# Filler matmuls on the tensor engine across the layernorms, the output projection tail and the end of the attention loop

A Trainium2 kernel in raw Bass, reviewed for correctness before it was run.

## The reference

~~~python
import numpy as np
import jax
import jax.numpy as jnp
def _softmax(x, axis=-1):
    return jax.nn.softmax(x, axis=axis)
def _gelu(x):
    return jax.nn.gelu(x, approximate=True)
def _silu(x):
    return jax.nn.silu(x)
def _sigmoid(x):
    return jax.nn.sigmoid(x)
def _layernorm(x, axis=-1, eps=1e-05):
    m = jnp.mean(x, axis=axis, keepdims=True)
    v = jnp.var(x, axis=axis, keepdims=True)
    return (x - m) / jnp.sqrt(v + eps)
def _scatter_add(tgt, idx, src, axis=0):
    return tgt.at[idx].add(src)
def _segment_sum(src, seg, n):
    return jax.ops.segment_sum(src, seg, n)
kernel_name = 'mk_seq_preln_d2_jaxref_r8_5be24e'
def setup_inputs(seed: int=0):
    np.random.seed(seed)
    _w = jnp.asarray
    def _L0_attn_setup():
        import jax, jax.numpy as jnp
        import numpy as np
        H = 128
        P = 64
        G = 8
        N = 128
        CS = 128
        K = 4
        DIM = 512
        INTER = H * P
        CONV_DIM = INTER + 2 * G * N
        EPS = 1e-05
        def segment_sum(x):
            T = x.shape[-1]
            x = jnp.repeat(x[..., None], T, axis=-1)
            x = jnp.where(jnp.tril(jnp.ones((T, T), dtype=bool), -1), x, 0.0)
            s = jnp.cumsum(x, axis=-2)
            return jnp.where(jnp.tril(jnp.ones((T, T), dtype=bool), 0), s, -jnp.inf)
        key = jax.random.key(seed)
        ks = jax.random.split(key, 8)
        Bz, L = (1, 256)
        return {'hidden_states': jax.random.normal(ks[0], (Bz, L, DIM), jnp.float32), 'in_proj_w': jax.random.normal(ks[1], (INTER + CONV_DIM + H, DIM), jnp.float32) * 0.02, 'conv_w': jax.random.normal(ks[2], (CONV_DIM, 1, K), jnp.float32) * 0.2, 'conv_b': jnp.zeros((CONV_DIM,), jnp.float32), 'dt_bias': jnp.log(jnp.exp(jnp.linspace(0.001, 0.1, H)) - 1.0).astype(jnp.float32), 'A_log': jnp.log(jax.random.uniform(ks[3], (H,), jnp.float32, 1.0, 16.0)), 'D': jnp.ones((H,), jnp.float32), 'norm_w': jnp.ones((INTER,), jnp.float32), 'out_proj_w': jax.random.normal(ks[4], (DIM, INTER), jnp.float32) * 0.02}
    _L0_attn_in = _L0_attn_setup()
    def _L0_ffn_setup():
        import jax, jax.numpy as jnp
        import numpy as np
        DIM = 512
        INTER = 1792
        SPARSITY = 32
        RANK = 16
        key = jax.random.key(seed)
        ks = jax.random.split(key, 5)
        B, T = (32, 1)
        x = jax.random.normal(ks[0], (B, T, DIM), dtype=jnp.float32)
        c1_w = jax.random.normal(ks[1], (RANK, DIM), dtype=jnp.float32) * (1.0 / np.sqrt(DIM))
        c2_w = jax.random.normal(ks[2], (INTER, RANK), dtype=jnp.float32) * (1.0 / np.sqrt(RANK))
        w1 = jax.random.normal(ks[3], (INTER, DIM), dtype=jnp.float32) * (1.0 / np.sqrt(DIM))
        w2t = jax.random.normal(ks[4], (INTER, DIM), dtype=jnp.float32) * (1.0 / np.sqrt(INTER))
        return {'x': x, 'c1_w': c1_w, 'c2_w': c2_w, 'w1': w1, 'w2t': w2t}
    _L0_ffn_in = _L0_ffn_setup()
    def _L1_attn_setup():
        import jax, jax.numpy as jnp
        import numpy as np
        B, S, H = (1, 256, 512)
        NH = 32
        Q_LORA, KV_LORA = (192, 64)
        QK_NOPE, QK_ROPE = (128, 64)
        Q_HEAD = QK_NOPE + QK_ROPE
        V_HEAD = 128
        key = jax.random.key(seed)
        ks = jax.random.split(key, 12)
        def lin(k, out_d, in_d):
            s = 1.0 / np.sqrt(in_d)
            return jax.random.uniform(k, (out_d, in_d), jnp.float32, -s, s)
        return {'hidden_size': jax.random.normal(ks[0], (B, S, H), jnp.float32), 'Wq_c': lin(ks[1], Q_LORA, H), 'bq_c': jnp.zeros((Q_LORA,), jnp.float32), 'Wq_up': lin(ks[2], NH * Q_HEAD, Q_LORA), 'bq_up': jnp.zeros((NH * Q_HEAD,), jnp.float32), 'Wkv_c': lin(ks[3], KV_LORA + QK_ROPE, H), 'bkv_c': jnp.zeros((KV_LORA + QK_ROPE,), jnp.float32), 'Wkv_up': lin(ks[4], NH * (QK_NOPE + V_HEAD), KV_LORA), 'bkv_up': jnp.zeros((NH * (QK_NOPE + V_HEAD),), jnp.float32), 'Wo': lin(ks[5], H, V_HEAD), 'bo': jnp.zeros((H,), jnp.float32)}
    _L1_attn_in = _L1_attn_setup()
    def _L1_ffn_setup():
        import jax, jax.numpy as jnp
        import numpy as np
        IN_F = 512
        OUT_F = 512
        N_CLUSTERS = 64
        THRESHOLD = 0.01
        TEMPERATURE = 0.1
        BATCH, SEQ = (4, 256)
        key = jax.random.key(seed)
        k1, k2, k3, k4, k5 = jax.random.split(key, 5)
        s = 1.0 / np.sqrt(IN_F)
        return {'input': jax.random.normal(k1, (BATCH, SEQ, IN_F), dtype=jnp.float32), 'weight': jax.random.normal(k2, (OUT_F, IN_F), dtype=jnp.float32) * s, 'bias': jax.random.uniform(k3, (OUT_F,), dtype=jnp.float32, minval=-s, maxval=s), 'centroids': jax.random.normal(k4, (N_CLUSTERS, IN_F), dtype=jnp.float32) * s, 'assignments': jax.random.randint(k5, (OUT_F,), 0, N_CLUSTERS, dtype=jnp.int32)}
    _L1_ffn_in = _L1_ffn_setup()
    _d = {'L0_attn_hidden_states': _L0_attn_in['hidden_states'], 'L0_attn_in_proj_w': _L0_attn_in['in_proj_w'], 'L0_attn_conv_w': _L0_attn_in['conv_w'], 'L0_attn_conv_b': _L0_attn_in['conv_b'], 'L0_attn_dt_bias': _L0_attn_in['dt_bias'], 'L0_attn_A_log': _L0_attn_in['A_log'], 'L0_attn_D': _L0_attn_in['D'], 'L0_attn_norm_w': _L0_attn_in['norm_w'], 'L0_attn_out_proj_w': _L0_attn_in['out_proj_w'], 'L0_ffn_c1_w': _L0_ffn_in['c1_w'], 'L0_ffn_c2_w': _L0_ffn_in['c2_w'], 'L0_ffn_w1': _L0_ffn_in['w1'], 'L0_ffn_w2t': _L0_ffn_in['w2t'], 'L1_attn_Wq_c': _L1_attn_in['Wq_c'], 'L1_attn_bq_c': _L1_attn_in['bq_c'], 'L1_attn_Wq_up': _L1_attn_in['Wq_up'], 'L1_attn_bq_up': _L1_attn_in['bq_up'], 'L1_attn_Wkv_c': _L1_attn_in['Wkv_c'], 'L1_attn_bkv_c': _L1_attn_in['bkv_c'], 'L1_attn_Wkv_up': _L1_attn_in['Wkv_up'], 'L1_attn_bkv_up': _L1_attn_in['bkv_up'], 'L1_attn_Wo': _L1_attn_in['Wo'], 'L1_attn_bo': _L1_attn_in['bo'], 'L1_ffn_weight': _L1_ffn_in['weight'], 'L1_ffn_bias': _L1_ffn_in['bias'], 'L1_ffn_centroids': _L1_ffn_in['centroids'], 'L1_ffn_assignments': _L1_ffn_in['assignments']}
    _x0 = _d['L0_attn_hidden_states']
    _d['L0_attn_hidden_states'] = jax.random.normal(jax.random.fold_in(jax.random.key(seed), 1), (4, 256, 512), dtype=_x0.dtype)
    del _x0
    return _d
def reference(L0_attn_hidden_states, L0_attn_in_proj_w, L0_attn_conv_w, L0_attn_conv_b, L0_attn_dt_bias, L0_attn_A_log, L0_attn_D, L0_attn_norm_w, L0_attn_out_proj_w, L0_ffn_c1_w, L0_ffn_c2_w, L0_ffn_w1, L0_ffn_w2t, L1_attn_Wq_c, L1_attn_bq_c, L1_attn_Wq_up, L1_attn_bq_up, L1_attn_Wkv_c, L1_attn_bkv_c, L1_attn_Wkv_up, L1_attn_bkv_up, L1_attn_Wo, L1_attn_bo, L1_ffn_weight, L1_ffn_bias, L1_ffn_centroids, L1_ffn_assignments):
    def _L0_attn_ref(hidden_states, in_proj_w, conv_w, conv_b, dt_bias, A_log, D, norm_w, out_proj_w):
        import jax, jax.numpy as jnp
        import numpy as np
        H = 128
        P = 64
        G = 8
        N = 128
        CS = 128
        K = 4
        DIM = 512
        INTER = H * P
        CONV_DIM = INTER + 2 * G * N
        EPS = 1e-05
        def segment_sum(x):
            T = x.shape[-1]
            x = jnp.repeat(x[..., None], T, axis=-1)
            x = jnp.where(jnp.tril(jnp.ones((T, T), dtype=bool), -1), x, 0.0)
            s = jnp.cumsum(x, axis=-2)
            return jnp.where(jnp.tril(jnp.ones((T, T), dtype=bool), 0), s, -jnp.inf)
        Bz, L, _ = hidden_states.shape
        proj = hidden_states @ in_proj_w.T
        gate = proj[..., :INTER]
        hBC = proj[..., INTER:INTER + CONV_DIM]
        dt = proj[..., INTER + CONV_DIM:]
        xc = jnp.transpose(hBC, (0, 2, 1))
        xc = jax.lax.conv_general_dilated(xc, conv_w, (1,), [(K - 1, 0)], dimension_numbers=('NCH', 'OIH', 'NCH'), feature_group_count=CONV_DIM) + conv_b[None, :, None]
        hBC = jax.nn.silu(jnp.transpose(xc, (0, 2, 1)))
        x = hBC[..., :INTER].reshape(Bz, L, H, P)
        Bm = hBC[..., INTER:INTER + G * N].reshape(Bz, L, G, N)
        Cm = hBC[..., INTER + G * N:].reshape(Bz, L, G, N)
        Bm = jnp.repeat(Bm, H // G, axis=2)
        Cm = jnp.repeat(Cm, H // G, axis=2)
        dt = jax.nn.softplus(dt + dt_bias)
        A = -jnp.exp(A_log)
        D_residual = D[None, None, :, None] * x
        A_dt = A[None, None, :] * dt
        x_dt = x * dt[..., None]
        Cn = L // CS
        Ac = jnp.transpose(A_dt.reshape(Bz, Cn, CS, H), (0, 3, 1, 2))
        xch = x_dt.reshape(Bz, Cn, CS, H, P)
        Bch = Bm.reshape(Bz, Cn, CS, H, N)
        Cch = Cm.reshape(Bz, Cn, CS, H, N)
        A_cumsum = jnp.cumsum(Ac, axis=-1)
        Lmat = jnp.exp(segment_sum(Ac))
        Gm = jnp.einsum('bclhn,bcshn->bclsh', Cch, Bch)
        M = Gm * jnp.transpose(Lmat, (0, 2, 3, 4, 1))
        Y_diag = jnp.einsum('bclsh,bcshp->bclhp', M, xch)
        decay_states = jnp.exp(A_cumsum[..., -1:] - A_cumsum)
        B_decay = Bch * jnp.transpose(decay_states, (0, 2, 3, 1))[..., None]
        states = jnp.einsum('bclhn,bclhp->bchpn', B_decay, xch)
        states_cat = jnp.concatenate([jnp.zeros_like(states[:, :1]), states], axis=1)
        A_last = jnp.pad(A_cumsum[..., -1], ((0, 0), (0, 0), (1, 0)))
        decay_chunk = jnp.exp(segment_sum(A_last))
        new_states = jnp.einsum('bhij,bjhpn->bihpn', decay_chunk, states_cat)
        states = new_states[:, :-1]
        state_decay = jnp.transpose(jnp.exp(A_cumsum), (0, 2, 3, 1))
        Y_off = jnp.einsum('bclhn,bchpn->bclhp', Cch, states) * state_decay[..., None]
        y = (Y_diag + Y_off).reshape(Bz, L, H, P) + D_residual
        y = y.reshape(Bz, L, INTER)
        var = jnp.mean(jnp.square(y), axis=-1, keepdims=True)
        y = y * jax.lax.rsqrt(var + EPS) * norm_w
        y = y * jax.nn.silu(gate)
        return y @ out_proj_w.T
    def _L0_ffn_ref(x, c1_w, c2_w, w1, w2t):
        import jax, jax.numpy as jnp
        import numpy as np
        DIM = 512
        INTER = 1792
        SPARSITY = 32
        RANK = 16
        B, T, M = x.shape
        xf = x.reshape(B * T, M)
        inter = xf @ c1_w.T @ c2_w.T
        n_blocks = INTER // SPARSITY
        blk = inter.reshape(B * T, n_blocks, SPARSITY)
        idx = jnp.argmax(blk, axis=-1) + jnp.arange(0, INTER, SPARSITY)
        w1_g = w1[idx]
        w2_g = w2t[idx]
        h = jax.nn.relu(jnp.einsum('bkm,bm->bk', w1_g, xf))
        out = jnp.einsum('bk,bkm->bm', h, w2_g)
        return out.reshape(B, T, M)
    def _L1_attn_ref(hidden_size, Wq_c, bq_c, Wq_up, bq_up, Wkv_c, bkv_c, Wkv_up, bkv_up, Wo, bo):
        import jax, jax.numpy as jnp
        import numpy as np
        B, S, H = (1, 256, 512)
        NH = 32
        Q_LORA, KV_LORA = (192, 64)
        QK_NOPE, QK_ROPE = (128, 64)
        Q_HEAD = QK_NOPE + QK_ROPE
        V_HEAD = 128
        b, s, _ = hidden_size.shape
        q_c = hidden_size @ Wq_c.T + bq_c
        q = (q_c @ Wq_up.T + bq_up).reshape(b, s, NH, Q_HEAD).transpose(0, 2, 1, 3)
        kv = hidden_size @ Wkv_c.T + bkv_c
        kv_nope, kv_rope = (kv[..., :KV_LORA], kv[..., KV_LORA:])
        kvu = (kv_nope @ Wkv_up.T + bkv_up).reshape(b, s, NH, QK_NOPE + V_HEAD).transpose(0, 2, 1, 3)
        k_nope, v = (kvu[..., :QK_NOPE], kvu[..., QK_NOPE:])
        k_rope = jnp.broadcast_to(kv_rope[:, None, :, :], (b, NH, s, QK_ROPE))
        k = jnp.concatenate([k_nope, k_rope], axis=-1)
        scores = jnp.einsum('bhqd,bhkd->bhqk', q, k) / np.sqrt(Q_HEAD)
        attn = jax.nn.softmax(scores, axis=-1)
        o = jnp.einsum('bhqk,bhkv->bhqv', attn, v)
        out = jnp.einsum('bhsv,Hv->bsH', o, Wo) + bo
        return out
    def _L1_ffn_ref(input, weight, bias, centroids, assignments):
        import jax, jax.numpy as jnp
        import numpy as np
        IN_F = 512
        OUT_F = 512
        N_CLUSTERS = 64
        THRESHOLD = 0.01
        TEMPERATURE = 0.1
        BATCH, SEQ = (4, 256)
        shape = input.shape
        x = input.reshape(-1, shape[-1])
        dots = jax.nn.softmax(x @ centroids.T / TEMPERATURE, axis=-1)
        hits = dots > THRESHOLD
        query_sel = jnp.any(hits, axis=1)
        cluster_sel = jnp.any(hits, axis=0)
        row_sel = cluster_sel[assignments]
        dense = x @ weight.T + bias
        out = jnp.where(query_sel[:, None] & row_sel[None, :], dense, jnp.zeros((), dense.dtype))
        return out.reshape(*shape[:-1], -1)
    x = L0_attn_hidden_states
    x = x + _L0_attn_ref(_layernorm(x, axis=-1), L0_attn_in_proj_w, L0_attn_conv_w, L0_attn_conv_b, L0_attn_dt_bias, L0_attn_A_log, L0_attn_D, L0_attn_norm_w, L0_attn_out_proj_w)
    x = x + _L0_ffn_ref(_layernorm(x, axis=-1), L0_ffn_c1_w, L0_ffn_c2_w, L0_ffn_w1, L0_ffn_w2t)
    x = x + _L1_attn_ref(_layernorm(x, axis=-1), L1_attn_Wq_c, L1_attn_bq_c, L1_attn_Wq_up, L1_attn_bq_up, L1_attn_Wkv_c, L1_attn_bkv_c, L1_attn_Wkv_up, L1_attn_bkv_up, L1_attn_Wo, L1_attn_bo)
    x = x + _L1_ffn_ref(_layernorm(x, axis=-1), L1_ffn_weight, L1_ffn_bias, L1_ffn_centroids, L1_ffn_assignments)
    return x
_drawn_inputs = setup_inputs
def setup_inputs(seed=0):
    import zlib
    import numpy as np
    out = dict(_drawn_inputs(seed))
    spreads = {'L0_attn_conv_b': (0.0, 0.1),
     'L0_attn_D': (1.0, 0.2),
     'L0_attn_norm_w': (1.0, 0.2),
     'L1_attn_bq_c': (0.0, 0.8),
     'L1_attn_bq_up': (0.0, 0.8),
     'L1_attn_bkv_c': (0.0, 0.1),
     'L1_attn_bkv_up': (0.0, 0.1),
     'L1_attn_bo': (0.0, 0.1)}
    factors = {'L0_attn_dt_bias': 8.0,
     'L0_attn_A_log': 8.0,
     'L1_attn_Wq_c': 3.913,
     'L1_attn_Wq_up': 3.587,
     'L1_ffn_bias': 3.752}
    for name, (base, spread) in spreads.items():
        noise = np.random.default_rng([zlib.crc32(name.encode()), seed]).standard_normal(out[name].shape)
        drawn = base * np.exp(spread * noise) if base else spread * noise
        out[name] = jnp.asarray(drawn.astype(out[name].dtype))
    for name, factor in factors.items():
        out[name] = (out[name] * factor).astype(out[name].dtype)
    return out
~~~

## The kernel before

This version passed the check below.

Parts that the change does not touch are left out, as marked.

~~~python
from contextlib import ExitStack
import concourse.bass as bass
from concourse import mybir
ALU = mybir.AluOpType
ACT = mybir.ActivationFunctionType
F32 = mybir.dt.float32
BF16 = mybir.dt.bfloat16
F32R = mybir.dt.float32r
I32 = mybir.dt.int32
AX_X = mybir.AxisListType.X
P = 128
D = 512
KD = D // P
TOK = 1024
NB, SEQ = 4, 256
CH = 128
NU = TOK // CH
HALF = TOK // 2
H0, HP, G0, NST = 128, 64, 8, 128
INTER0 = H0 * HP
TPG = INTER0 // G0 // P
NT = G0 * TPG
PPG = TPG // 2
BPG = TPG + 1
NBLK = G0 * BPG
EPS = 1e-5
F1, SP1 = 1792, 32
FT1 = F1 // P
QF = F1 // 4
NF = 2 * FT1
RANK = 16
NH, QL, KVL, DN, DR, DV = 32, 192, 64, 128, 64, 128
NPAIR = NH // 2
NV = 2 * NB * NPAIR
QROWS = QL - P + 1
QB = QL - P
NC = 64
A, B, C, E, Y0, Y1, T, S = range(8)
XB, GB, LB, YB = 0, 2, 4, 6
BCAT = 4
QUERY_AT = {2: (0, 2), 3: (0, 3), 4: (1, 0), 5: (1, 1), 7: (1, 2)}
QUERY_AT.update({2 * NB * i + v: (i + (v > 1), j) for i in range(1, NPAIR) for v, j in ((1, 3), (3, 0), (5, 1), (7, 2))
                 if i + (v > 1) < NPAIR})
WO_TO = ((A, C, E, T), (Y0, Y1, T, S))
# ... lines 45 to 51 left out
def bass_layers(nc, d, out):
    with ExitStack() as ctx:
        def sb(name, shape, dt=F32):
            return ctx.enter_context(nc.sbuf_tensor(name, shape, dt))
        def sem(name):
            return ctx.enter_context(nc.semaphore(name))
        PS = ctx.enter_context(nc.psum_tensor("PS", [P, 8, 512], F32))
# ... lines 59 to 68 left out
        cst = sb("cst", [P, 4 * P + SP1 + 8])
        identF, causal, onesD, ones = (cst[:, n * P:(n + 1) * P] for n in range(4))
        rev = cst[:, 4 * P:4 * P + SP1]
        epsc = cst[:, 4 * P + SP1:4 * P + SP1 + 1]
        identB = sb("identB", [P, P], BF16)
        ARW = 25960
# ... lines 75 to 99 left out
        GT = r(2, TOK + HALF)
# ... lines 101 to 126 left out
        LNW = r.at
# ... lines 128 to 153 left out
        HW = QL + 1 + KVL
# ... lines 155 to 206 left out
        s = {n: sem("s_" + n) for n in (
            "cst_in x_in0 x_in1 first_in prm_in x1 ln_h ln_l w_in whi wlo wo_in wohi wolo zhi zlo x2 x3 x4 x4p ln_mean ln_m ln_mw ln_rc ln_rw ln_xc ln_sq ln_var ln_sd ln_xn link "
            "dt_ps dt_v dt_set dt_abs dt_e dt_A dt_dt dt_T logs scr rows0 rows1 sq_set "
            "bc_ps x_ps g_ps T_ps fromend Y_ps G_ps o_ps c_x c_bc th_x th_bc th_g fall exps "
            "sqd ssz ssq conv_x conv_bc xs bcs sgd xdt used yv zd z_last gtm oacc prm f0_ps f0_sd f0_rc rows_w ol_ps ol_x ol_m tap dt_sb "
            "f_in c2_in c1_set c2_r c1_ps t1h t1 in_ps mx eq eqT_ps eqT first_ps mT w_f0 w_f1 h_ps hs hs_h hs_l fw1h fw1l fw2h fw2l f_out "
            "a_in qc_ps qc qc_h qc_l w_h0 w_h1 w_v0 w_v1 qb qb_ps cb_ps cb cb_h cb_l q_ps qp ql s_ps nmx p_e p_n pT_ps pT pv_ps oT oT_l wvh wvl wv_ps bvs wo_ps "
# ... lines 214 to 234 left out
        FREED = {"act": "sqd", "dve": "used yv", "pool": "ssq zlo"}
        decay = nc.dram_tensor("decay", [H0, TOK], F32).ap()
# ... lines 237 to 347 left out
        def _(po):
# ... lines 349 to 410 left out
            R = slice(HP, P)
# ... lines 412 to 431 left out
                    po.wait_ge(s["cb_l"], 2 * i)
                if i >= 2:
                    values_low(i - 2)
                k, R = i % 2, slice(QB, P)
                nc.gpsimd.tensor_tensor(lABl[:, k, 0::2], lAB[:, k, 0::2], lABh[:, k, 0::2].bitcast(F32), ALU.subtract)\
                    .then_inc(s["cb_l"], 1)
                po.wait_ge(s["cb_l"], 2 * i + 1)
                nc.gpsimd.tensor_tensor(lABh[R, k, 1::2], lAB[R, k, 1::2], lABh[R, k, 1::2].bitcast(F32), ALU.subtract)\
                    .then_inc(s["cb_l"], 1)
            po.wait_ge(s["cb_l"], 2 * NPAIR)
            for i in range(NPAIR - 2, NPAIR):
                values_low(i)
            for k in range(KD):
                po.wait_ge(s["wd_h"], k + 1)
                nc.gpsimd.tensor_tensor(w_dl[:, k], w_d[:, k], w_dh[:, k].bitcast(F32), ALU.subtract).then_inc(s["wd_l"], 1)
            po.wait_ge(s["ln_h"], 6)
            nc.gpsimd.tensor_tensor(xnl[:, :, half(1)], xn[:, :, half(1)], xnh[:, :, half(1)].bitcast(F32), ALU.subtract)\
                .then_inc(s["ln_l"], 1)
            for m in range(KD):
                po.wait_ge(s["dn_m"], m + 1)
                nc.gpsimd.tensor_tensor(x[:, m, half(0)], x[:, m, half(0)], dn[:, m, half(0)], ALU.add).then_inc(s["x4p"], 1)
        @block.tensor
        def _(pe):
            mm = nc.tensor.matmul
            def narrow(bank, at, ones_of, v, h):
                for k in range(v.shape[1]):
                    for c in range(4):
                        last = mm(PS[32 * c:32 * c + 32, bank, at:at + P], ones_of[:, 0:32], v[:, k, chunk(h, c)],
                                  start=(k == 0), stop=(k == v.shape[1] - 1))
                return last
            def widen(first, at, v):
                for c in range(4):
                    R = slice(32 * c, 32 * c + 1)
                    last = mm(PS[:, first + c, at:at + P], ones[R], v[R], start=True, stop=True)
                return last
            def widen_pair(j, v):
                for q in range(2):
                    c = 2 * q + j
                    R = slice(32 * c, 32 * c + 1)
                    last = mm(PS[:, T + q, col(j)], ones[R], v[R], start=True, stop=True)
                return last
            def mean(n, h):
                narrow(4 * h, P, onesD, x, h).then_inc(s["ln_mean"], 1)
            def mean_wide(n, h, sd=sdn):
                pe.wait_ge(s["ln_m"], 2 * n + h + 1)
                widen(4 * h, 0, sd[:, col(h)]).then_inc(s["ln_mw"], 1)
            def spread(n, h):
                pe.wait_ge(s["ln_sq"], 2 * n + h + 1)
                narrow(4 * h, P, onesD, sq, h).then_inc(s["ln_var"], 1)
            def spread_wide(n, h, sd=sdn):
                pe.wait_ge(s["ln_rc"], 2 * n + h + 1)
                widen(4 * h, 0, sd[:, col(2 + h)]).then_inc(s["ln_rw"], 1)
            def layernorm(n, ready, clear=None, sd=sdn):
                def first(h):
                    for name, count in ready[h]:
                        pe.wait_ge(s[name], count)
                    mean(n, h)
                first(0)
                if clear:
                    pe.wait_ge(s[clear[0]], clear[1])
                    mean_wide(n, 0, sd)
                    first(1)
                else:
                    first(1)
                    mean_wide(n, 0, sd)
                mean_wide(n, 1, sd)
                for h in range(2):
                    spread(n, h)
                for h in range(2):
                    spread_wide(n, h, sd)
            def project(bank, w, h):
                for k in range(KD):
                    last = mm(PS[:, bank], w[:, k], xn[:, k, half(h)], start=(k == 0), stop=(k == KD - 1))
                return last
            def split(bank, terms):
                for n, (ah, al, bh, bl) in enumerate(terms):
                    mm(PS[:, bank], ah, bh, start=(n == 0), stop=False)
                    mm(PS[:, bank], ah, bl, start=False, stop=False)
                    last = mm(PS[:, bank], al, bh, start=False, stop=(n == len(terms) - 1))
                return last
            def weigh_in(bank, k, part, h):
                return split(bank, [(wh[:, k, col(part * KD + kk)], wl[:, k, col(part * KD + kk)],
                                     xnh[:, kk, half(h)], xnl[:, kk, half(h)]) for kk in range(KD)])
            pe.wait_ge(s["cst_in"], 16)
            pe.wait_ge(s["dt_set"], 1)
            layernorm(0, ([("x_in0", 16)], [("x_in1", 16)]), sd=sd)
            pe.wait_ge(s["dt_set"], 3)
            for h in range(2):
                pe.wait_ge(s["ln_l"], h + 1)
                weigh_in(LB + h, 0, 0, h).then_inc(s["dt_ps"], 1)
            def wide(bank, k, part):
                for h in range(2):
                    last = weigh_in(bank + h, k, part, h)
                return last
            def out_part(m, bank):
                for h in range(2):
                    last = split(bank + h, [(woh[:, kk, col(m)], wol[:, kk, col(m)], zh[:, kk, half(h)], zl[:, kk, half(h)])
                                            for kk in range(2)])
                last.then_inc(s["o_ps"], 1)
            def turn(t, k):
                pe.wait_ge(s["xs"], t + 1)
                pe.wait_ge(s["yv"], t + 1)
                for u in range(NU):
                    last = nc.tensor.transpose(PS[:, YB + u // 4, col(u % 4)], xs[:, k, col(u)], identF)
                last.then_inc(s["T_ps"], 1)
            def diagonal(bank):
                for u in range(NU):
                    last = mm(PS[:, bank + u // 4, col(u % 4)], Bs[:, col(u)], Cs[:, col(u)], start=True, stop=True)
                last.then_inc(s["G_ps"], 1)
            def beside():
                for b in range(NB):
                    last = mm(PS[:, GB, col(b)], Bs[:, col(2 * b)], Cs[:, col(2 * b + 1)], start=True, stop=True)
                last.then_inc(s["G_ps"], 1)
            def outputs(t):
                pe.wait_ge(s["xdt"], t + 1)
                pe.wait_ge(s["used"], 3 * t + 4)
                for u in range(NU):
                    if u % 2:
                        for hh in range(2):
                            H = slice(HP * hh, HP * hh + HP)
                            mm(PS[H, YB + u // 4, col(u % 4)], xdt[:, u - 1, H],
                               ring[:, 2, col(u // 4 * 4 + 2 * hh + u // 2 % 2)], start=True, stop=False)
                    for hh in range(2):
                        H = slice(HP * hh, HP * hh + HP)
                        last = mm(PS[H, YB + u // 4, col(u % 4)], xdt[:, u, H], ring[:, hh, col(u)],
                                  start=(u % 2 == 0), stop=True)
                    if t == NT - 1 and u == NU // 2 - 1:
                        last.then_inc(s["Y_ps"], 1)
                last.then_inc(s["Y_ps"], 1)
            def last_slot(t, k, q):
                pe.wait_ge(s["oacc"], 2 * t - 4)
                pe.wait_ge(s["wolo"], q + 1)
                pe.wait_ge(s["zlo"], 2 * q + 3)
                out_part(2 * k, GB)
                turn(t, k)
                pe.wait_ge(s["used"], 3 * t + 3)
                out_part(2 * k + 1, XB)
                outputs(t)
            def group(g, first=False, final=False):
                for i in range(TPG):
# ... lines 572 to 578 left out
                    if side is not None:
                        pe.wait_ge(s["oacc"], 2 * t - 4)
                    if side in (0, 1):
                        pe.wait_ge(s["wlo"], bc_order(g) + 1)
# ... lines 583 to 588 left out
                    if n is not None:
# ... lines 590 to 595 left out
                        else:
                            pe.wait_ge(s["oacc"], 2 * t - 5)
                        wide(XB, (o + 1) % 2, 0).then_inc(s["x_ps"], 1)
                    turn(t, k)
                    if n is not None:
# ... lines 601 to 608 left out
                        else:
                            pe.wait_ge(s["oacc"], 2 * t - 4)
                        wide(GB, (o + 1) % 2, 1).then_inc(s["g_ps"], 1)
                    if outs:
# ... lines 613 to 615 left out
                        pe.wait_ge(s["zlo"], 2 * q + 3)
                        out_part(2 * k, XB)
                        pe.wait_ge(s["sgd"], t + 2)
                        out_part(2 * k + 1, GB)
                    outputs(t)
            pe.wait_ge(s["wlo"], 1)
            wide(XB, 1, 0).then_inc(s["bc_ps"], 1)
            wide(GB, 1, 1).then_inc(s["bc_ps"], 1)
            pe.wait_ge(s["dt_dt"], 1)
            for q in range(2):
                for u in range(4):
                    last = nc.tensor.transpose(PS[:, YB + q, col(u)], dtv[:, col(4 * q + u)], identF)
                last.then_inc(s["dt_T"], 1)
            pe.wait_ge(s["wlo"], 2)
            pe.wait_ge(s["dt_v"], 2)
            wide(LB, 0, 0).then_inc(s["x_ps"], 1)
            pe.wait_ge(s["logs"], 1)
            pe.wait_ge(s["dt_sb"], 2)
            for u in range(NU):
                last = nc.tensor.transpose(PS[:, YB + u // 4, col(u % 4)], logs[:, col(u)], identF)
            last.then_inc(s["dt_T"], 1)
            pe.wait_ge(s["dt_sb"], 3)
            wide(YB, 0, 1).then_inc(s["g_ps"], 1)
            pe.wait_ge(s["conv_bc"], 2)
            pe.wait_ge(s["bcs"], 2)
            diagonal(XB)
            beside()
            pe.wait_ge(s["sgd"], 1)
            groups(group)
            pe.wait_ge(s["ssq"], NT)
            for h in range(2):
                pe.wait_ge(s["sqd"], NT + 1 + h)
                for k, v in enumerate((sumsq, ysq)):
                    for c in range(4):
                        last = mm(PS[32 * c:32 * c + 32, LB + h, col(2)], ones[:, 0:32], v[:, chunk(h, c)], start=(k == 0), stop=(k == 1))
                last.then_inc(s["f0_ps"], 1)
            pe.wait_ge(s["wolo"], NT // 2)
            pe.wait_ge(s["zlo"], NT)
            def last_part(n):
                h, m = divmod(n, KD)
                if m == 0:
                    pe.wait_ge(s["z_last"], h + 1)
                if n < KD:
                    pe.wait_ge(s["oacc"], 2 * (NT - 2))
                else:
                    pe.wait_ge(s["ol_x"], n - KD + 1)
                split(XB + n % KD, [(woh_last[:, kk, col(m)], wol_last[:, kk, col(m)], zh[:, kk, half(h)], zl[:, kk, half(h)])
                                    for kk in range(2)]).then_inc(s["ol_ps"], 1)
            def c1_part(h, bank, ks):
                for k in ks:
                    last = mm(PS[:, bank], c1[:, k], xn[:, k, half(h)], start=(k == 0), stop=(k == KD - 1))
                if k == KD - 1:
                    last.then_inc(s["c1_ps"], 1)
            def in_part(v):
                u, q = divmod(v, 2)
                if v >= 2:
                    pe.wait_ge(s["eq"], v - 1)
                if v in (0, NU):
                    pe.wait_ge(s["c2_r"], 2)
                    pe.wait_ge(s["t1"], 2 + v // NU)
                for n in range(2 * q, 2 * q + 2):
                    last = mm(PS[:, n, 0:QF], t1[:, col(u)], c2r[:, n * QF:(n + 1) * QF], start=True, stop=True)
                last.then_inc(s["in_ps"], 1)
            last_part(0)
            pe.wait_ge(s["f0_rc"], 2)
            pe.wait_ge(s["yv"], NT + 2)
            for h in range(2):
                last = widen(LB, h * P, sd[:, col(h)])
            last.then_inc(s["rows_w"], 1)
            for n in range(1, 7):
                last_part(n)
            pe.wait_ge(s["x1"], KD)
            pe.wait_ge(s["ol_x"], KD + 1)
            mean(1, 0)
            last_part(7)
            pe.wait_ge(s["ol_x"], 2 * KD)
            mean_wide(1, 0)
            pe.wait_ge(s["x1"], 2 * KD)
            mean(1, 1)
            mean_wide(1, 1)
            spread(1, 0)
            spread_wide(1, 0)
            spread(1, 1)
            pe.wait_ge(s["f_in"], 16 * 4)
            pe.wait_ge(s["ln_xn"], 3)
            c1_part(0, A, range(2))
            spread_wide(1, 1)
            c1_part(0, A, range(2, KD))
            in_part(0)
            in_part(1)
            pe.wait_ge(s["ln_xn"], 4)
            c1_part(1, Y0, range(2))
            def turn_part(v):
                pe.wait_ge(s["eq"], v + 1)
                if v >= 2:
                    pe.wait_ge(s["eqT"], v - 1)
                for n in range(FT1 // 2):
                    last = nc.tensor.transpose(PS[:, T + v % 2].bitcast(BF16)[:, col(n)], eq[:, v % 2, col(n)], identB[:, :])
                last.then_inc(s["eqT_ps"], 1)
            def first_part(v):
                pe.wait_ge(s["eqT"], v + 1)
                if v:
                    pe.wait_ge(s["mT"], v)
                else:
                    pe.wait_ge(s["t1"], 3)
                for bank, blocks in ((Y0, slice(0, 4)), (Y1, slice(4, FT1 // 2))):
                    n = (blocks.stop - blocks.start) * P
                    last = mm(PS[:, bank, 0:n], ahead, eqT[:, v % 2, blocks], start=True, stop=True)
                last.then_inc(s["first_ps"], 1)
            def hidden(n):
                pe.wait_ge(s["fw1l"], n + 1)
                if n >= 2:
                    pe.wait_ge(s["hs"], n - 1)
# ... lines 729 to 791 left out
            def fold(i):
# ... lines 793 to 797 left out
                for n in range(4):
                    last = mm(PS[:, B, SEQ + n * KVL:SEQ + (n + 1) * KVL], w[:, n // 2, col(n % 2)], w[:, n // 2, 2 * P + 1:],
                              start=True, stop=True)
                if i < 2:
                    fold_bias(i, 0)
                if i == 0:
                    pe.wait_ge(s["a_in"], 16 * 11)
                    mm(PS[KVL:, B, KVL:KVL + NH], bias_rows, identF[0:NH, 0:NH], start=True, stop=True).then_inc(s["qb_ps"], 1)
                last.then_inc(s["cb_ps"], 1)
            def fold_bias(i, at):
                w = w_h[:, i % 2]
                for hh in range(2):
                    last = mm(PS[0:KVL, B, at + hh:at + hh + 1], w[:, hh, 2 * P + 1:], w[:, hh, 2 * P:2 * P + 1], start=True, stop=True)
                last.then_inc(s["qb_ps"], 1)
            def query(i, j):
# ... lines 813 to 816 left out
                R = slice(0, QB)
                a, b, k = 2 * hh, 2 * hh + 1, i % 2
                to = PS[:, query_bank(i, j)]
                if i == 0:
                    pe.wait_ge(s["qc_l"], 3 * h + 2)
                mm(to, lABh[:, k, a], qcAh[:, half(h)], start=True, stop=False)
                mm(to, lABh[:, k, a], qcAl[:, half(h)], start=False, stop=False)
                mm(to, lABl[:, k, a], qcAh[:, half(h)], start=False, stop=False)
                mm(to, lABh[:, k, b], qcBh[:, half(h)], start=False, stop=False)
                mm(to, lABh[:, k, b], qcBl[:, half(h)], start=False, stop=True).then_inc(s["q_ps"], 1)
            def scores(w):
                i, v = divmod(w, 2 * NB)
# ... lines 829 to 837 left out
                for q in range(2):
                    to, c, keys = PS[:, C + w % 2, q * SEQ:(q + 1) * SEQ], col(2 * b + q), slice(b * SEQ, (b + 1) * SEQ)
                    mm(to, qh[i % 2][:, hh, c], kvh[:, keys], start=True, stop=False)
                    mm(to, qh[i % 2][:, hh, c], kvl[:, keys], start=False, stop=False)
                    last = mm(to, ql[i % 2][:, hh, c], kvh[:, keys], start=False, stop=True)
                last.then_inc(s["s_ps"], 1)
            def turn_p(w):
# ... lines 845 to 880 left out
            def project_out(h):
# ... lines 882 to 884 left out
                else:
                    pe.wait_ge(s["pT"], NV - 1)
                for m in range(KD):
                    mm(PS[:, WO_TO[h][m]], w_oT[:, col(m)], osum[:, half(h)], start=True, stop=True).then_inc(s["wo_ps"], 1)
            fold(0)
            pe.wait_ge(s["a_in"], 16 * 11)
            pe.wait_ge(s["ln_xn"], 5)
            latent_A(0, A)
            pe.wait_ge(s["x2"], 2)
            mean(2, 1)
            mean_wide(2, 1)
            fold(1)
            latent_B(0, C)
            spread(2, 1)
            latent_kv(0, E)
            spread_wide(2, 1)
            pe.wait_ge(s["qc"], 2)
            query(0, 0)
            query(0, 1)
            for w in range(0, NV + 6, 2):
                i, v = divmod(w, 2 * NB)
                if w < NV:
                    scores(w)
                if w == 0:
                    pe.wait_ge(s["ln_xn"], 6)
                    latent_A(1, Y0)
                if w < NV:
                    scores(w + 1)
                if w == 0:
                    latent_B(1, Y1)
                    latent_kv(1, S)
                if w == 2:
                    keys_turned()
                if 4 <= w < NV + 4:
                    values(w // 2 - 2, i, v)
                if w == NV + 2:
                    project_out(0)
                if v in (0, 4) and w >= NV:
                    sum_up(i - 1, v // 4)
                for u in (w, w + 1):
                    if 2 <= u < NV + 2:
                        turn_p(u - 2)
                for u in (w, w + 1):
                    if u in QUERY_AT:
                        query(*QUERY_AT[u])
                if v in (0, 4) and 2 * NB <= w < NV:
                    sum_up(i - 1, v // 4)
            def dense(m, h):
                n = KD * h + m
                if n in (2, 3):
                    pe.wait_ge(s["dn_b"], n - 1)
                if n == 0:
                    project(C, w_d[:, :, col(0)], 0).then_inc(s["dn_ps"], 1)
                    return
                pe.wait_ge(s["wd_l"], KD)
                pe.wait_ge(s["ln_l"], 5 + h)
                split(KD + m if h else C + m % 2, [(w_dh[:, k, col(m)], w_dl[:, k, col(m)], xnh[:, k, half(h)], xnl[:, k, half(h)])
                                                   for k in range(KD)]).then_inc(s["dn_ps"], 1)
            def logits(h):
                for k in range(KD):
                    for q in range(2):
                        tokens = slice(h * HALF + q * SEQ, h * HALF + (q + 1) * SEQ)
                        last = mm(PS[q * NC:(q + 1) * NC, A, h * SEQ:(h + 1) * SEQ], w_c[:, k], xn[:, k, tokens],
                                  start=(k == 0), stop=(k == KD - 1))
                last.then_inc(s["ct_ps"], 1)
            def logits_turned(h):
                pe.wait_ge(s["ct_sb"], h + 1)
                for j in range(2):
                    last = nc.tensor.transpose(PS[:, B, col(2 * h + j)], lg[:, col(2 * h + j)], identF)
                last.then_inc(s["ct_ps"], 1)
            def query_row(h, bank):
                for c in range(4):
                    last = mm(PS[:, bank, col(c)], ones, diag[:, 4 * h + 2 * (c % 2) + c // 2], start=True, stop=True)
                last.then_inc(s["qs_ps"], 1)
            pe.wait_ge(s["x3"], KD)
            mean(3, 0)
            mean_wide(3, 0)
            project_out(1)
            spread(3, 0)
            pe.wait_ge(s["x3"], 2 * KD)
            mean(3, 1)
            spread_wide(3, 0)
            mean_wide(3, 1)
            pe.wait_ge(s["d_in"], 16 * 5)
            pe.wait_ge(s["ln_xn"], 7)
            logits(0)
            dense(0, 0)
            spread(3, 1)
            logits_turned(0)
            dense(1, 0)
            spread_wide(3, 1)
            dense(2, 0)
            pe.wait_ge(s["ln_xn"], 8)
            logits(1)
            logits_turned(1)
            dense(3, 0)
            dense(0, 1)
            pe.wait_ge(s["hit"], 1)
            for u in range(NU):
                last = mm(PS[0:NC, A, 0:1], hit[:, u], ones[:, 0:1], start=(u == 0), stop=(u == NU - 1))
            last.then_inc(s["cnt_ps"], 1)
            dense(1, 1)
            pe.wait_ge(s["csel"], 2)
            for k in range(KD):
                last = mm(PS[:, A, k:k + 1], oneh[0:NC, col(k)], csel[0:NC], start=True, stop=True)
            last.then_inc(s["cnt_ps"], 1)
            pe.wait_ge(s["hit"], 2)
# ... lines 992 to 997 left out
        def _(ac):
# ... lines 999 to 1003 left out
            def square(n, h, y=xn):
                ac.wait_ge(s["ln_xc"], 2 * n + h + 1)
                act(sq[:, :, half(h)], y[:, :, half(h)], ACT.Square).then_inc(s["ln_sq"], 1)
            def root(n, h, bank, at=P, sd=sdn):
# ... lines 1008 to 1019 left out
            for h in range(2):
                ac.wait_ge(s["ln_xn"], h + 1)
                act(xnh[:, :, half(h)], xn0[:, :, half(h)], ACT.Copy).then_inc(s["ln_h"], 1)
            def high(order):
# ... lines 1024 to 1026 left out
            def fall_of(t, k, hh, bank=LB):
                if hh == 0:
                    ac.wait_ge(s[f"rows{k}"], 16 * (t // 2) + 16)
                if bank == LB:
                    ac.wait_ge(s["used"], 3 * t + hh + 1)
                else:
                    ac.wait_ge(s["oacc"], 2 * t - 5)
                L = pair_of(bank)
                for u in range(NU):
# ... lines 1036 to 1040 left out
            def exp_of(t, k, freed=3):
                ac.wait_ge(s["fromend"], t + 1)
                ac.wait_ge(s["used"], 3 * t + freed)
                for b in range(NB):
                    for hh in range(2):
                        last = act(PS[:, LB + b // 2, col(2 * hh + b % 2)], rowB[:, 2 * k + hh, col(2 * b + 1)], ACT.Exp,
                                   bias=fromend[:, k, b, hh:hh + 1])
                last.then_inc(s["exps"], 1)
# ... lines 1049 to 1055 left out
            def c_x(n, k):
                ac.wait_ge(s["x_ps"], n + 1)
                act(both(xs[:, k]), pair_of(XB if n else LB), ACT.Identity, bias=prm[:, n, 4:5], scale=prm[:, n, 3:4])\
                    .then_inc(s["c_x"], 1)
            def th_x(n, k):
# ... lines 1061 to 1065 left out
            def c_bc(g, m):
                ac.wait_ge(s["bc_ps"], 2 * g + m + 1)
                act(both((Bs, Cs)[m]), pair_of(XB if g == 0 and m == 0 else GB), ACT.Identity, bias=prm_bc[:, 2 * g + m, 4:5],
                    scale=prm_bc[:, 2 * g + m, 3:4]).then_inc(s["c_bc"], 1)
            def th_bc(g, m):
# ... lines 1071 to 1075 left out
            def group(g, first=False, final=False):
                for i in range(TPG):
# ... lines 1078 to 1081 left out
                    if final and i == TPG - 1:
                        fall_of(t, k, 1, XB)
                        exp_of(t, k, freed=2)
                        squares(t - 1)
# ... lines 1086 to 1171 left out
            def last_root(h):
                ac.wait_ge(s["f0_ps"], h + 1)
                act(sd[:, col(h)], PS[:, LB + h, col(2)], ACT.Sqrt, bias=epsc, scale=1.0 / INTER0).then_inc(s["f0_sd"], 1)
            def t1_high(h, bank):
                ac.wait_ge(s["c1_ps"], h + 1)
# ... lines 1177 to 1207 left out
            for v in range(2 * NU):
# ... lines 1209 to 1213 left out
                if v in (4, 8):
                    h = v // 4 - 1
                    ac.wait_ge(s["ln_xn"], h + 3)
                    act(xnh[:, :, half(h)], xn[:, :, half(h)], ACT.Copy).then_inc(s["ln_h"], 1)
                if v in (10, 12):
# ... lines 1219 to 1313 left out
            query(0, 1)
            for w in range(0, NV + 6, 2):
                i, v = divmod(w, 2 * NB)
                if NV - 6 <= w <= NV and w % 2 == 0:
                    dense_high((w - NV + 6) // 2)
                if w < NV:
                    exp(w)
                if w == 0:
                    latent_A(1, Y0)
                if w == 2:
                    ac.wait_ge(s["qc_ps"], 7)
                    act(kvT, PS[:, S].rearrange("p (u c) -> p u c", u=NU), ACT.Copy).then_inc(s["qc"], 1)
                if 4 <= w < NV + 4:
                    ac.wait_ge(s["pv_ps"], w // 2 - 1)
                if v == fold_step(i) and i + 2 < NPAIR:
                    fold(i + 2)
                elif v == fold_step(i) + 2 and i + 2 < NPAIR:
                    fold_bias(i + 2, SEQ)
                if 4 <= w < NV + 4:
                    value(w // 2 - 2)
                if v == 6 and i < NPAIR:
                    values_high(i)
                if 2 <= w < NV + 2:
                    copy(w - 2)
                if w < NV:
                    exp(w + 1)
                if w == 0:
                    latent_B(1, Y1)
                    latent_kv(1, S)
                if 2 <= w < NV + 2:
                    copy(w - 1)
                for u in (w, w + 1):
# ... lines 1346 to 1358 left out
            def high_half(h):
                ac.wait_ge(s["ln_xn"], 7 + h)
                act(xnh[:, :, half(h)], xn[:, :, half(h)], ACT.Copy).then_inc(s["ln_h"], 1)
            high_half(0)
# ... lines 1363 to 1376 left out
        def _(ve):
            V = nc.vector
# ... lines 1379 to 1383 left out
            def center(n, h, xn=xn):
                ve.wait_ge(s["ln_mw"], 2 * n + h + 1)
                tt(in_chunks(xn[:, :, half(h)]), in_chunks(x[:, :, half(h)]), wide_row(4 * h, 0), ALU.subtract)\
                    .then_inc(s["ln_xc"], 1)
            def inverse(n, h, sd=sdn):
                ve.wait_ge(s["ln_sd"], 2 * n + h + 1)
                V.reciprocal(sd[:, col(2 + h)], sd[:, col(2 + h)]).then_inc(s["ln_rc"], 1)
            def scaled(n, h, xn=xn):
                ve.wait_ge(s["ln_rw"], 2 * n + h + 1)
                tt(in_chunks(xn[:, :, half(h)]), in_chunks(xn[:, :, half(h)]), wide_row(4 * h, 0), ALU.mult)\
                    .then_inc(s["ln_xn"], 1)
            def layernorm(n, xn=xn, sd=sdn):
                for h in range(2):
# ... lines 1397 to 1401 left out
            ve.wait_ge(s["cst_in"], 16)
            V.memset(ones, 1.0).then_inc(s["dt_set"], 1)
            V.tensor_copy(identB[:, :], identF)
            for h in range(2):
# ... lines 1406 to 1423 left out
            for h in range(2):
                ve.wait_ge(s["dt_ps"], h + 1)
                ts(dtv[:, half(h)], PS[:, LB + h], hv[:, 0:1], None, ALU.add).then_inc(s["dt_v"], 1)
            ve.wait_ge(s["dt_v"], 2)
            stt(dte, dtv, -1.0, dtv, ALU.mult, ALU.min).then_inc(s["dt_abs"], 1)
# ... lines 1429 to 1456 left out
            def conv_bc(g, m, order):
                ve.wait_ge(s["c_bc"], 2 * g + m + 1)
                for k in range(1, 4):
                    tap((Bs, Cs)[m], XB if g == 0 and m == 0 else GB, prm_bc[:, 2 * g + m], k, s["conv_bc"], order)
            def silu_bc(g, m):
                ve.wait_ge(s["th_bc"], 2 * g + m + 1)
                stt((Bs, Cs)[m], (thx if g == 0 and m == 0 else thc), 1.0, (Bs, Cs)[m], ALU.add, ALU.mult).then_inc(s["bcs"], 1)
            def turned(t):
                ve.wait_ge(s["T_ps"], t + 1)
                tt(xdt.rearrange("p u (h c) -> p u h c", h=2), pair_of(YB).rearrange("p q (u h c) -> p (q u) h c", u=4, h=2),
                   across(dtT[:, :, bass.ds(2 * t, 2)].unsqueeze(3), (P, NU, 2, HP)), ALU.mult).then_inc(s["xdt"], 1)
            def weigh(t, hh, bank=LB):
                ve.wait_ge(s["exps"], 3 * t + hh + 1)
                by = GT[:, t // TPG % 2]
                if hh < 2:
                    tt(both(ring[:, hh]), pair_of(bank), both(by[:, 0:TOK]), ALU.mult).then_inc(s["used"], 1)
                else:
                    tt(ring[:, 2].rearrange("p (f h t) -> p f h t", f=2, h=2), pair_of(LB).rearrange("p f (h t) -> p f h t", h=2),
                       across(by[:, TOK:].rearrange("p (f t) -> p f t", f=2).unsqueeze(2), (P, 2, 2, SEQ)), ALU.mult)\
                        .then_inc(s["used"], 1)
            def out_sum(m, bank, count):
                ve.wait_ge(s["o_ps"], count)
                tt(both(sq[:, m]), both(sq[:, m]), pair_of(bank), ALU.add).then_inc(s["oacc"], 1)
            def diagonal(g, bank):
                ve.wait_ge(s["G_ps"], 2 * g + 1)
# ... lines 1482 to 1575 left out
            def last_sum(n):
                h, m = divmod(n, KD)
                o = sq[:, m, half(h)]
                ve.wait_ge(s["ol_ps"], n + 1)
                tt(o, o, PS[:, XB + n % KD], ALU.add).then_inc(s["ol_x"], 1)
                if m == 0:
                    ve.wait_ge(s["rows_w"], 1)
                ve.wait_ge(s["ol_x"], n + 1)
                o = o.rearrange("p (c t) -> p c t", t=P)
                tt(o, o, PS[:, LB:LB + 4, col(h)], ALU.mult).then_inc(s["ol_m"], 1)
            def t1_sum(h, bank):
                if h == 0:
# ... lines 1588 to 1597 left out
            last_low(1)
            ve.wait_ge(s["oacc"], 2 * (NT - 2))
            for n in range(2 * KD):
                last_sum(n)
# ... lines 1602 to 1606 left out
            for b in range(4):
                R = slice(32 * b, 32 * b + SP1)
# ... lines 1609 to 1629 left out
            for n in range(NF):
# ... lines 1631 to 1640 left out
                if n == FT1 + 4:
                    ve.wait_ge(s["ln_mw"], 5)
                    tt(in_pairs(xn[:, :, half(0)]), in_pairs(x[:, :, half(0)]), paired_row(), ALU.subtract).then_inc(s["ln_xc"], 1)
                if n == FT1 + 8:
                    inverse(2, 0)
                if n == FT1 + 11:
                    ve.wait_ge(s["ln_rw"], 5)
                    tt(in_pairs(xn[:, :, half(0)]), in_pairs(xn[:, :, half(0)]), paired_row(), ALU.mult).then_inc(s["ln_xn"], 1)
            ve.wait_ge(s["x2"], 2)
            def latent_low(n, h):
# ... lines 1651 to 1748 left out
def layout(np, v):
# ... lines 1750 to 1752 left out
    L = {}
# ... lines 1754 to 1764 left out
    GN = G0 * NST
# ... lines 1766 to 1806 left out
def kernel(**inputs):
# ... lines 1808 to 1812 left out
    d = {n: nc.dram_tensor("in_" + n, a.shape, mybir.dt.from_np(a.dtype), kind="ExternalInput").ap()
         for n, a in arrays.items()}
    d["scr"] = nc.dram_tensor("scr", [3, H0, TOK], BF16).ap()
    out = nc.dram_tensor("out", [P, KD, TOK], F32, kind="ExternalOutput").ap()
# ... lines 1817 to 1821 left out
~~~

## The change

The change keeps the tensor engine busy while it would otherwise wait, so that its clock gate stays at full rate for the matmuls that follow. A helper `busy(n, bank)` issues n bf16 matmuls on the constant `ones`, viewed as bf16, and writes their unused result into the last 128 columns of a PSUM bank that is idle at that point. Calls are placed in the gaps of layernorms 0, 1 and 3, before and during the last output projection, around the first FFN matmuls and at the drain of the attention loop. A few added waits hold a filler back until its bank is free.

~~~diff
--- before.py
+++ after.py
@@ -452,8 +452,12 @@
                 nc.gpsimd.tensor_tensor(x[:, m, half(0)], x[:, m, half(0)], dn[:, m, half(0)], ALU.add).then_inc(s["x4p"], 1)
         @block.tensor
         def _(pe):
             mm = nc.tensor.matmul
+            filler = ones.bitcast(BF16)
+            def busy(n, bank):
+                for _ in range(n):
+                    mm(PS[:, bank, 3 * P:], filler[:, 0:P], filler[:, 0:P], start=True, stop=True)
             def narrow(bank, at, ones_of, v, h):
                 for k in range(v.shape[1]):
                     for c in range(4):
                         last = mm(PS[32 * c:32 * c + 32, bank, at:at + P], ones_of[:, 0:32], v[:, k, chunk(h, c)],
@@ -493,13 +497,19 @@
                     first(1)
                 else:
                     first(1)
                     mean_wide(n, 0, sd)
+                busy(16, S)
                 mean_wide(n, 1, sd)
+                pe.wait_ge(s["ln_xc"], 2 * n + 1)
+                busy(30, B)
                 for h in range(2):
                     spread(n, h)
+                    busy(12, C + h)
                 for h in range(2):
                     spread_wide(n, h, sd)
+                pe.wait_ge(s["ln_xn"], 2 * n + 1)
+                busy(60, B)
             def project(bank, w, h):
                 for k in range(KD):
                     last = mm(PS[:, bank], w[:, k], xn[:, k, half(h)], start=(k == 0), stop=(k == KD - 1))
                 return last
@@ -513,8 +523,9 @@
                 return split(bank, [(wh[:, k, col(part * KD + kk)], wl[:, k, col(part * KD + kk)],
                                      xnh[:, kk, half(h)], xnl[:, kk, half(h)]) for kk in range(KD)])
             pe.wait_ge(s["cst_in"], 16)
             pe.wait_ge(s["dt_set"], 1)
+            busy(24, A)
             layernorm(0, ([("x_in0", 16)], [("x_in1", 16)]), sd=sd)
             pe.wait_ge(s["dt_set"], 3)
             for h in range(2):
                 pe.wait_ge(s["ln_l"], h + 1)
@@ -643,8 +654,9 @@
             pe.wait_ge(s["sgd"], 1)
             groups(group)
             pe.wait_ge(s["ssq"], NT)
             for h in range(2):
+                busy(8 + 14 * h, LB + 1)
                 pe.wait_ge(s["sqd"], NT + 1 + h)
                 for k, v in enumerate((sumsq, ysq)):
                     for c in range(4):
                         last = mm(PS[32 * c:32 * c + 32, LB + h, col(2)], ones[:, 0:32], v[:, chunk(h, c)], start=(k == 0), stop=(k == 1))
@@ -652,8 +664,11 @@
             pe.wait_ge(s["wolo"], NT // 2)
             pe.wait_ge(s["zlo"], NT)
             def last_part(n):
                 h, m = divmod(n, KD)
+                if n == 0:
+                    pe.wait_ge(s["oacc"], 2 * (NT - 2))
+                    busy(14, XB)
                 if m == 0:
                     pe.wait_ge(s["z_last"], h + 1)
                 if n < KD:
                     pe.wait_ge(s["oacc"], 2 * (NT - 2))
@@ -687,21 +702,30 @@
             pe.wait_ge(s["x1"], KD)
             pe.wait_ge(s["ol_x"], KD + 1)
             mean(1, 0)
             last_part(7)
+            pe.wait_ge(s["ol_x"], 2 * KD - 1)
+            busy(12, B)
             pe.wait_ge(s["ol_x"], 2 * KD)
             mean_wide(1, 0)
+            busy(24, S)
             pe.wait_ge(s["x1"], 2 * KD)
             mean(1, 1)
+            busy(10, S)
             mean_wide(1, 1)
+            pe.wait_ge(s["ln_xc"], 3)
+            busy(24, B)
             spread(1, 0)
+            busy(32, B)
             spread_wide(1, 0)
             spread(1, 1)
+            busy(20, S)
             pe.wait_ge(s["f_in"], 16 * 4)
             pe.wait_ge(s["ln_xn"], 3)
             c1_part(0, A, range(2))
             spread_wide(1, 1)
             c1_part(0, A, range(2, KD))
+            busy(32, B)
             in_part(0)
             in_part(1)
             pe.wait_ge(s["ln_xn"], 4)
             c1_part(1, Y0, range(2))
@@ -914,11 +938,14 @@
                     latent_B(1, Y1)
                     latent_kv(1, S)
                 if w == 2:
                     keys_turned()
+                if NV <= w < NV + 4:
+                    busy(20, A)
                 if 4 <= w < NV + 4:
                     values(w // 2 - 2, i, v)
                 if w == NV + 2:
+                    busy(24, A)
                     project_out(0)
                 if v in (0, 4) and w >= NV:
                     sum_up(i - 1, v // 4)
                 for u in (w, w + 1):
@@ -959,12 +986,15 @@
             pe.wait_ge(s["x3"], KD)
             mean(3, 0)
             mean_wide(3, 0)
             project_out(1)
+            pe.wait_ge(s["ln_xc"], 7)
+            busy(14, B)
             spread(3, 0)
             pe.wait_ge(s["x3"], 2 * KD)
             mean(3, 1)
             spread_wide(3, 0)
+            busy(24, S)
             mean_wide(3, 1)
             pe.wait_ge(s["d_in"], 16 * 5)
             pe.wait_ge(s["ln_xn"], 7)
             logits(0)
~~~

## The check

The check is the build for the chip, then a run in the instruction-level simulator with its race detector on. The run must end, and the outputs must be finite and agree with the reference within bounds. The ways it can end:

A. it passes
B. a data race: two accesses to the same memory (SBUF, PSUM or DRAM) that nothing orders, a PSUM bank conflict among them
C. a semaphore race: a wait that different increments can meet, or an increment or clear that is not ordered with a wait and can change what the wait sees
D. deadlock or hang: instructions wait on each other for ever, whether the build finds the cycle, the simulator stops, or the run times out
E. NaN or inf turns up in an output or on the way
F. wrong values: finite, but they differ from the reference by more than the check allows
G. a read of memory that was never written or still holds another tile's data, or an access out of bounds
H. the build refuses the kernel: no space, an operand or instruction that the hardware rules do not allow, or a check of the builder such as low-precision accumulation
I. the chip stops the program with an error

## The review, before the run

**Operands.** `filler = ones.bitcast(BF16)` reads a constant that the vector engine sets with `V.memset(ones, 1.0).then_inc(s["dt_set"], 1)`. The tensor engine waits for `dt_set` 1 before the first `busy(24, A)`. The halves of fp32 1.0 are bf16 0 and 1, so everything is finite. Output is fp32, 128 columns inside one bank. A narrowing bitcast on a sliced view is already used in `turn_part`. Build and uninitialised reads look safe.

**Accumulation.** Each filler has `start=True`, which clears the written-bits of its whole bank. No filler lands in a bank with an open group: the split `c1_part` group is in A, and the filler after it is in B.

**Added waits.** `ln_xc` 1, 3 and 7 follow `ln_mw` 1, 3 and 7, already issued. `ln_xn` 1 follows `ln_rw` 1. `ol_x` 7 needs only `last_part(6)`. `oacc` 2*(NT-2) was already awaited. There is no cycle, and in the visible code each of these semaphores is raised by the vector engine in order.

**PSUM banks.** The Trainium skill's PSUM page says a tensor-engine write collides with a vector read of the same bank and quadrant even at other columns. Using columns `3 * P:` is therefore not enough; the whole bank must be free.

- Layernorm 0: S is used before `mean_wide(0, 1)`. B, C and E are used after `ln_xc` 1, and B after `ln_xn` 1. Safe.
- `busy(8 + 14 * h, LB + 1)`: `outputs(NT-1)` waited for `used` 3*NT+1, so the last `weigh` has left bank 5. `last_root(0)` reads bank 4. Safe.
- `busy(14, XB)`: all `out_sum` reads are done by `oacc`. Safe.
- `busy(12, B)` after `ol_x` 7: bank 1 was last read by `last_sum(5)`, which raised `ol_x` 6. Safe.
- Later layernorm 1 fillers: B after `ln_xc` 3, S after `x1` 8 and after `ln_sq` 4, B after `ln_xn` 3. Safe.
- Layernorm 3: B after `ln_xc` 7, S after `x3` 8. Safe.
- Attention tail in A: the last `query` is at u = 121, and the scores need its result before w = 128. `project_out(0)` takes A next. `query_bank` and the `sum_up` bank are not shown, so this is likely safe but not proven.

**Least trusted place.** This is `busy(24, S)` right after `mean_wide(1, 0)`. S is bank 7. `last_sum(n)` has two vector instructions. The first adds from `PS[:, XB + n % KD]` and raises `ol_x`. The second, `tt(o, o, PS[:, LB:LB + 4, col(h)], ALU.mult).then_inc(s["ol_m"], 1)`, reads banks 4 to 7.

For n = 7 the tensor engine has waited for `ol_x` 8, which only the first instruction raises. The multiply starts on that same value, so at that moment it is still to run.

The other wait before the filler is `ln_m` 3. It depends on `mean(1, 0)`, appears to be raised by the scalar engine, and says nothing about `ol_m` 8. The wait that covers the multiply is `pe.wait_ge(s["x1"], 2 * KD)`, and it stands one line after the filler. The old code touched banks 4 to 7 only after it.

In time it is close. The multiply takes about (120+512)/0.96 ≈ 660 ns. The four fp32 matmuls of `mean_wide` take perhaps 0.85 µs if fp32 costs four passes. They may just miss each other, but nothing orders them. Columns 384:512 and 128:256 do not overlap, so values survive; only a bank-level check sees it.

The existing code hints that the check works by bank: the scalar engine waits for `pv_ps` before `fold`, a wait that looks useful only if the two share bank B.

**Numerics.** No result reads the filler columns before a `start=True` matmul rewrites them.

Chances: A 0.32, B 0.58, C 0.02, D 0.02, E 0.01, F 0.02, G 0.01, H 0.01, I 0.01

Forecast: B

## The result

The version failed with a data race.

~~~text
PsumBankConflict: PSUM bank conflict (core 0): PE WRITE(PS) and the earlier DVE READ(PS) both use PSUM bank 7, partitions 0-31, and nothing orders them: the earlier instruction is DVE instruction #962 and engine PE is only synchronized with DVE instructions through #961. Two engines may not access one 2048-byte PSUM bank within the same 32-partition quadrant at the same time, reads included and whether or not their bytes overlap (here partitions 0-127 on DVE and 0-127 on PE): the bank is one single-ported RAM per partition and the hardware does not arbitrate. On trn2 the NEFF runs to completion and NRT reports TRAINIUM_NC_ERROR_TYPE_PSUM_COLLISION (NRT_EXEC_COMPLETED_WITH_ERR, code 1004), a colliding read can return corrupted data and a colliding Activation or DVE write is mostly dropped; measured for every pairing of a PE write, an Activation read or write and a DVE read or write in one block, clean across quadrants and across banks. Order the two with a semaphore wait, or put them on different banks. (neuron-cc's scheduler fences such pairs, in a pass concourse does not run; Tile serializes the accesses to each PSUM bank.)
Prior Instruction I-22239 : DVE TensorTensor wait:S[s_ol_x]>=8 out=[dt.float32@sq_set+3584:[[4096, 128], [1, 512]]] in=[dt.float32@sq_set+3584:[[4096, 128], [1, 512]], dt.float32@PS_set+2176:[[4096, 128], [512, 4], [1, 128]]] op=AluOpType.mult  update:S[s_ol_m]++1
Current Instruction I-9871 :  PE Matmult out=[dt.float32@PS_set+3968:[[4096, 128], [1, 128]]] in=[dt.bfloat16@cst_set+768:[[1104, 128], [1, 128]], dt.bfloat16@cst_set+768:[[1104, 128], [1, 128]]] start_tensor_calc=True stop_tensor_calc=True tile_size=(128, 128) tile_position=(0, 0) 
~~~

## The repair

A later version passed the same check. Against the failing version:

~~~diff
--- before.py
+++ after.py
@@ -701,19 +701,20 @@
                 last_part(n)
             pe.wait_ge(s["x1"], KD)
             pe.wait_ge(s["ol_x"], KD + 1)
             mean(1, 0)
             last_part(7)
             pe.wait_ge(s["ol_x"], 2 * KD - 1)
             busy(12, B)
             pe.wait_ge(s["ol_x"], 2 * KD)
             mean_wide(1, 0)
-            busy(24, S)
+            pe.wait_ge(s["ol_m"], 2 * KD)
+            busy(20, S)
             pe.wait_ge(s["x1"], 2 * KD)
             mean(1, 1)
             busy(10, S)
             mean_wide(1, 1)
             pe.wait_ge(s["ln_xc"], 3)
             busy(24, B)
             spread(1, 0)
             busy(32, B)
             spread_wide(1, 0)
~~~

## Why

The fault is `busy(24, S)`, placed between `mean_wide(1, 0)` and `pe.wait_ge(s["x1"], 2 * KD)`. It writes bank 7 while nothing orders it after the last vector read of that bank.

The message identifies both sides. The PE write starts at `PS_set+3968`. With 512 fp32 per bank, 3968 = 7*512 + 384, so this is bank 7 from column 384, which is `PS[:, bank, 3 * P:]` with `S` = 7. Its operands at bf16 offset 768 of `cst` are fp32 offset 384, the start of `ones`. It is therefore a filler.

The earlier read is the multiply of `last_sum(7)`:

- Its output is at `sq_set+3584` = 3*1024 + 512, which is `sq[:, 3, half(1)]`. That gives m = 3, h = 1 and n = 7.
- Its second input is at `PS_set+2176` = 4*512 + 128, with count 4 and step 512. That is `PS[:, LB:LB + 4, col(h)]`, so banks 4 to 7.
- It waits for `ol_x` at 8 and raises `ol_m`.

`last_sum(n)` consists of two vector instructions. The add reads bank `XB + n % KD` and raises `ol_x`. The multiply waits for that same count, reads banks 4 to 7 and raises `ol_m`.

Before the filler the tensor engine had waited for `ol_x` at `2 * KD` = 8. That wait frees banks 0 to 3, which `mean_wide(1, 0)` writes. It shows only that the add of n = 7 is done, and that value also releases the multiply. This fits the statement that PE is synchronized with DVE "only … through #961" while the reader is #962.

The other wait in between is `ln_m` at 3, inside `mean_wide(1, 0)`. It belongs to `mean(1, 0)`, which is issued before `last_part(7)`. The code that raises it is left out, but the message shows that it does not cover the multiply.

In the version before, the next tensor-engine writes to banks 4 to 7 were those of `mean(1, 1)` and `mean_wide(1, 1)`. Both came after the `x1` wait, and that version passed. The change put a write to bank 7 in front of that wait.

The repair adds `pe.wait_ge(s["ol_m"], 2 * KD)` before the filler. `last_sum` runs for n = 0 to 7 and raises `ol_m` once each time, and nothing else in the code shown raises it, so 8 is reached only when the multiply of n = 7 has completed. This is a true order between the read and the write, so it cures the fault and does not merely quiet the check. It adds no cycle: the multiply needs `ol_x` 8 and `rows_w` 1, and both depend on tensor work issued earlier.

The change from `busy(24, S)` to `busy(20, S)` has nothing to do with the race, since one filler matmul would be enough to conflict. All other fillers shown stay as they were in the version that passed, so the check accepts them.

The smaller repair with only the added wait and 24 fillers is not run. Moving the filler behind the `x1` wait should also serve, and is not run either. The code that raises `x1` is left out. That its wait covers the multiply rests on the earlier pass, not on a visible line.

## On a chip

Yes, if the two overlap in time: the Trainium skill's PSUM page says a tensor-engine write and a vector read in one bank and quadrant raise a collision even at disjoint columns, the run ends with status 1004, and the reader mostly gets wrong data, here the scaled output-projection sums in `sq`. Whether the first fillers would really meet the multiply depends on timing, which no run above shows.

## The review in hindsight

The forecast was right in letter, place and cause. The deciding step was to split `last_sum(n)` into its two vector instructions and ask which of them raises the awaited semaphore: "the tensor engine has waited for `ol_x` 8, which only the first instruction raises." Together with the remark that `x1` "stands one line after the filler", this gives exactly the pair the tool printed.

One sentence is wrong as a statement about the machine: "Columns 384:512 and 128:256 do not overlap, so values survive; only a bank-level check sees it." The review itself had said earlier that other columns of the bank still collide. By the skill's PSUM page a colliding read can return wrong data, so disjoint columns do not protect the read on a chip.

The estimate that the two "may just miss each other" also carried no weight. The checker asked for an order, and the chance of 0.32 for a pass was generous once none had been found. The doubt over the fillers in bank A at the attention tail is closed by the later pass, which kept them.

## What to carry to other kernels

When work is inserted into a gap, list every engine that last touched its PSUM bank and find the wait that proves that access complete; a wait standing one line later does not count. Where one routine reads PSUM in two instructions, each with its own semaphore, the first one's count does not show that the second has finished with its banks. Unused columns of a bank do not make it free, because the conflict is by bank and quadrant.
